# A change to a kernel

A Trainium2 kernel in raw Bass. Each change is traced through the code before it is run; then its result is given, and at the end why.

## The inputs

From the reference program:

~~~python
kernel_name = 'mk_gnn_resnorm_d4_gnn_r32_f1d2d3'
~~~

The reference program's inputs, by name, type and shape:

~~~text
x: float32 [3125, 64]
src: int32 [100000]
dst: int32 [100000]
edge_type_32: int32 [100000]
L0_gnn_W1a: float32 [64, 128]
L0_gnn_b1a: float32 [128]
L0_gnn_W1b: float32 [128, 128]
L0_gnn_b1b: float32 [128]
L0_gnn_W2a: float32 [128, 128]
L0_gnn_b2a: float32 [128]
L0_gnn_W2b: float32 [128, 64]
L0_gnn_b2b: float32 [64]
L1_gnn_relation_emb: float32 [32, 64]
L1_gnn_W: float32 [128, 64]
L2_gnn_W: float32 [64, 64]
L2_gnn_att_src: float32 [64]
L2_gnn_att_dst: float32 [64]
L2_gnn_bias: float32 [64]
L2_gnn_W_ih: float32 [192, 64]
L2_gnn_W_hh: float32 [192, 64]
L2_gnn_b_ih: float32 [192]
L2_gnn_b_hh: float32 [192]
L3_gnn_W0: float32 [3, 64, 128]
L3_gnn_b0: float32 [128]
L3_gnn_W1: float32 [3, 128, 128]
L3_gnn_b1: float32 [128]
L3_gnn_W2: float32 [3, 128, 128]
L3_gnn_b2: float32 [128]
L3_gnn_W3: float32 [3, 128, 64]
L3_gnn_b3: float32 [64]
L3_gnn_ln_g: float32 [3, 128]
L3_gnn_ln_b: float32 [3, 128]
~~~

## The kernel

This version passes the check below. Parts that the changes do not touch are left out, as marked.

~~~python
import numpy as np
from contextlib import ExitStack
import concourse.bass as bass
from concourse import mybir
F32, F16 = mybir.dt.float32, mybir.dt.float16
I32, I16, U32 = mybir.dt.int32, mybir.dt.int16, mybir.dt.uint32
ALU = mybir.AluOpType
ACT = mybir.ActivationFunctionType
AXX = mybir.AxisListType.X
P = 128
N, D, E, NREL = 3125, 64, 100000, 32
NB = -(-N // P)
NPAD = NB * P
NT = -(-E // P)
TG = 4
NG = -(-NT // TG)
TP = NG * TG
RB = -(-NT // P)
LAST = E - (NT - 1) * P
# ... lines 20 to 25 stand in the diff
LO = 2048.0
BIG = 1.0e30
EPS = 1e-5
SLOPE = 0.2
class Line:
    def __init__(self, sem, step=1):
        self.sem, self.step, self.n = sem, step, 0
    def mark(self, ins):
        ins.then_inc(self.sem, self.step)
        self.n += self.step
        return (self, self.n)
class Program:
    def __init__(self, nc, ctx):
        self.nc, self.ctx = nc, ctx
        self.pe, self.dve, self.act, self.pool, self.sp = nc.tensor, nc.vector, nc.scalar, nc.gpsimd, nc.sync
# ... lines 41 to 47 left out
    def line(self, name, step=1):
        self.lines.append(Line(self.ctx.enter_context(self.nc.semaphore(name)), step))
        return self.lines[-1]
    def dma_line(self, name):
        return self.line(name, 16)
    def after(self, eng, *points):
        for pt in points:
            if pt is None:
                continue
            line, n = pt
            key = (id(eng), id(line))
            if self.waited.get(key, 0) < n:
                eng.wait_ge(line.sem, n)
                self.waited[key] = n
    def meet(self, engines=None):
        for eng in engines or self.engines:
            self.after(eng, *[(l, l.n) for l in (self.v, self.a, self.t, self.g) if l.n])
    def V(self, ins):
        return self.v.mark(ins)
    def A(self, ins):
        return self.a.mark(ins)
    def T(self, ins):
        return self.t.mark(ins)
    def G(self, ins):
        return self.g.mark(ins)
    def VV(self, ins):
        pt = self.v.mark(ins)
        self.after(self.dve, pt)
        return pt
# ... lines 77 to 80 left out
    cst.iota = sb("iota", [P, 256], F32)
    cst.pcol = sb("pcol", [P, 1], F32)
    cst.iota16 = sb("iota16", [P, NB * WIN], F16)
    cst.ident = sb("ident", [P, P], F32)
    cst.ident16 = sb("ident16", [P, P], F16)
    cst.ones = sb("ones", [P, P], F32)
# ... lines 87 to 101 left out
    done = []
    for blk in range(RB):
        bank = psum[blk % 2]
# ... lines 105 to 111 left out
def load_row(p, eng, row, least, most):
    return p.nc.values_load_multi_w_load_instructions(
        row, engines=[eng.engine], min_val=least, max_val=most,
        skip_runtime_bounds_check_because="the walk's steps stay in range by how they are counted")[1]
# ... lines 116 to 155 left out
def load_edges(p, sb, cst, dram, io):
    raws = {}
    for name, pad in (("src", NPAD), ("dst", NPAD), ("edge_type_32", 0)):
# ... lines 159 to 161 left out
        rest = NT - 1 - full
        p.after(p.sp, z)
        p.sp.dma_start(raw[:, 0:RB - 1, :], dram[name][0:full * P].rearrange("(b q c) -> q b c", q=P, c=P)).then_inc(io.sem, 16)
        p.sp.dma_start(raw[0:rest, RB - 1, :], dram[name][full * P:(NT - 1) * P].rearrange("(q c) -> q c", c=P)).then_inc(io.sem, 16)
        p.sp.dma_start(raw[rest:rest + 1, RB - 1, 0:LAST], dram[name][(NT - 1) * P:E].rearrange("(q c) -> q c", q=1)).then_inc(io.sem, 16)
# ... lines 167 to 171 left out
def rank_edges(p, sb, more, cst, psum, dram, A_arena, S):
    dve, pe, act, pool, sp = p.dve, p.pe, p.act, p.pool, p.sp
    io = p.dma_line("edges_in")
# ... lines 175 to 188 left out
        at = wr.mark(sp.dma_start(dram["rows16"][m].rearrange("(b q c) -> q b c", q=P, c=P), rows16[:, m, :, :]))
    S.pads = p.dma_line("pads")
# ... lines 191 to 225 left out
    arena = A_arena
# ... lines 227 to 229 left out
    before = arena[:, 2 * n_h:4 * n_h].bitcast(F32).rearrange("b (a k) -> b a k", a=NB)
    CH = 8
    chunks = TP // CH
    shared = sb("one_b_place_t", [P, 2 * CH * P], F32)
    one_b = shared[:, 0:CH * P * 3 // 2].bitcast(F16).rearrange("q (r t b) -> q r t b", r=3, t=CH)
    tally, total = [psum[0], psum[1]], psum[2]
    evac = []
# ... lines 237 to 280 left out
    rows = sb("rows", [P, 2, 2, CH * P], I16)
# ... lines 282 to 292 left out
    ranked, matched, looked, scat = [], [], [], p.dma_line("sorted_out")
# ... lines 294 to 310 left out
    def finish(c):
# ... lines 312 to 319 left out
        pt = p.V(dve.scalar_tensor_tensor(S.place[:, k0:k0 + CH], lo_i[:, :], float(NT), hi_i[:, :], ALU.mult, ALU.add))
# ... lines 321 to 341 left out
    return scat
def build_adjacency(p, sb, cst, psum, A, S):
    dve, pe, act = p.dve, p.pe, p.act
    A4 = A[:, :, :].rearrange("b a (j w) -> b a j w", w=WIN)
    table = schedule(p, sb, cst, psum, p.dma_line("walk_a"), S.win, TGA, ASTEPS, (TGA, 1), "_a")
    p.meet([dve, act, pe])
    RING = 3
    one_b = sb("src_hot", [P, RING, TGA, P], F16)
    one_c = sb("cell_hot", [P, RING, TGA, NB * WIN], F16)
# ... lines 351 to 387 stand in the diff
            if 0 <= it - lag < n:
                stage(it - lag)
def split(p, x, hi, lo, rest, ready):
    p.after(p.act, ready)
    p.after(p.dve, ready)
    c = p.A(p.act.activation(hi, x, ACT.Copy))
    p.after(p.dve, c)
    d = p.V(p.dve.tensor_tensor(rest, x, hi, ALU.subtract))
    p.after(p.act, d)
    return p.A(p.act.activation(lo, rest, ACT.Copy, scale=LO))
def gather_block(p, A, parts, J, bank, itself=None):
    w = parts.shape[2]
# ... lines 400 to 414 left out
def layer_norm(p, x, out, work, stat, f, eps=EPS, gain=None, shift=None):
    dve = p.dve
    nb = x.shape[1]
    mean, var = stat[:, 0, 0:nb], stat[:, 1, 0:nb]
    wide = lambda s: s.unsqueeze(2).to_broadcast([P, nb, f])
    p.VV(dve.tensor_reduce(mean, x, axis=AXX, op=ALU.add))
    p.VV(dve.tensor_scalar(mean, mean, 1.0 / f, None, ALU.mult))
    c = p.VV(dve.tensor_tensor(out, x, wide(mean), ALU.subtract))
    p.after(p.act, c)
    p.after(dve, p.A(p.act.activation(work, out, ACT.Square)))
    p.VV(dve.tensor_reduce(var, work, axis=AXX, op=ALU.add))
    v = p.VV(dve.tensor_scalar(var, var, 1.0 / f, eps, ALU.mult, ALU.add))
    rsqrt(p, var, stat[:, 2, 0:nb], stat[:, 3, 0:nb], v)
    c = p.VV(dve.tensor_tensor(out, out, wide(var), ALU.mult))
    if gain is not None:
# ... lines 430 to 436 stand in the diff
    R = 2
    low = sb("low" + tag, [P, R, w], F32)
    z = sb("z" + tag, [P, R, w], F32)
    zt = sb("zt" + tag, [w, R, P], F32)
    mid = sb("mid" + tag, [hid, R, P], F32)
    pt = {k: [None] * NB for k in ("z", "zt", "mid", "out", "gather", "turn", "first", "second")}
    def gather(i):
        bank = psum[i % 2]
        if i >= R:
            p.after(pe, pt["z"][i - R])
        pt["gather"][i] = gather_block(p, A, parts, i, bank, cst.ident16[:, :])
# ... lines 448 to 456 left out
        bank = psum[2 + i % 2]
# ... lines 458 to 465 left out
    def first(i):
        bank = psum[4 + i % 2]
        p.after(pe, pt["zt"][i])
        if i >= R:
            p.after(pe, pt["mid"][i - R])
        pt["first"][i] = p.T(pe.matmul(bank[0:hid, 0:P], wa, zt[:, i % R, :], start=True, stop=True))
        p.after(act, pt["first"][i])
        if i >= R:
            p.after(act, pt["second"][i - R])
        pt["mid"][i] = p.A(act.activation(mid[:, i % R, :], bank[0:hid, 0:P], ACT.Relu, bias=ba))
    def second(i):
# ... lines 477 to 485 stand in the diff
def layer_gin(p, sb, cst, psum, dram, A, x):
    dve, act = p.dve, p.act
# ... lines 488 to 499 stand in the diff
    res = parts1[:, :, :].bitcast(F32)
    scrap = parts2[:, :, 0:P].bitcast(F32)
    h = sb("gin_h", [P, 2, P], F32)
    rest = sb("gin_rest", [P, 2, P], F32)
# ... lines 504 to 529 stand in the diff
CH1 = 16
WRING = 5
BACK = 6
ROW = D + NREL
def to_lines(p, cst, psum, cols, work, scratch_line, line, ready):
    p.after(p.pe, ready, (p.a, p.a.n))
    copied = []
    for blk in range(RB):
        bank = psum[blk % 2]
# ... lines 539 to 545 left out
    full, rest = RB - 1, NT - (RB - 1) * P
    line.mark(p.sp.dma_start(scratch_line[0:full * P * P].rearrange("(b q c) -> q b c", q=P, c=P), work[:, 0:full, :]))
    return line.mark(p.sp.dma_start(scratch_line[full * P * P:NT * P].rearrange("(q c) -> q c", c=P), work[0:rest, full, :]))
def to_columns(p, cst, psum, scratch_line, work, cols, line, ready):
    full, rest = RB - 1, NT - (RB - 1) * P
    p.after(p.sp, ready)
    line.mark(p.sp.dma_start(work[:, 0:full, :], scratch_line[0:full * P * P].rearrange("(b q c) -> q b c", q=P, c=P)))
    got = line.mark(p.sp.dma_start(work[0:rest, full, :], scratch_line[full * P * P:NT * P].rearrange("(q c) -> q c", c=P)))
    p.after(p.pe, got, (p.a, p.a.n))
    copied = []
    for blk in range(RB):
        bank = psum[blk % 2]
# ... lines 558 to 564 left out
def carried_scan(p, cst, psum, wall, any_wall, x, out, tmp, carry, backward):
    dve, pe = p.dve, p.pe
    turn = (lambda ap: ap[:, ::-1]) if backward else (lambda ap: ap)
    last = 0 if backward else NT - 1
# ... lines 569 to 575 left out
    row = (lambda k: carry[0:1, k, ::-1]) if backward else (lambda k: carry[0:1, k, :])
# ... lines 577 to 588 left out
def sorted_edges(p, cst, psum, dram, carve, first, S, scat):
    dve, sp = p.dve, p.sp
    io = p.dma_line("sorted_in")
    p.after(sp, (scat, scat.n), (S.pads, S.pads.n))
    pair = first("sorted_pair", [P, NT, 2], I32)
    got = io.mark(sp.dma_start(pair, dram["sorted"].rearrange("(q k) c -> q k c", q=P)))
    S.src_f, S.typ_f = carve("sorted_src", [P, TP], F32), carve("sorted_type", [P, TP], F32)
    S.dst_i = carve("sorted_dst", [P, TP], I32)
    tmp_i = first("tmp_i", [P, TP], I32)
    S.first_a = first("sorted_block", [P, TP], F32)
# ... lines 599 to 615 left out
    at = to_lines(p, cst, psum, S.src_f, work, dram["src_line"][1:NT * P + 1], line, e)
    p.after(sp, at)
    near = first("near", [P, 3, NT], F32)
    for m in range(3):
        at = line.mark(sp.dma_start(near[:, m, :], dram["src_line"][m:m + NT * P].rearrange("(q k) -> q k", q=P)))
    p.after(dve, at)
    S.begin, S.end = carve("begin", [P, NT], F32), carve("end", [P, NT], F32)
    S.any_begin, S.any_end = carve("any_begin", [P, 2], F32), carve("any_end", [P, 2], F32)
# ... lines 624 to 629 left out
def attention_hop(p, carve0, cst, psum, dram, S, scores_w, x, ent, h_in, hop):
    dve, pe, act, pool, sp = p.dve, p.pe, p.act, p.pool, p.sp
# ... lines 632 to 637 left out
    second = carver(carve0[0], carve.at())
    rows = second("table_rows", [P, NB, ROW], F32)
    ht = second("ht", [D, 2, P], F32)
    turned, copied, made, evac = [], [], [], []
# ... lines 642 to 650 left out
    def score(i):
# ... lines 652 to 670 left out
    src_hot = third("src_hot", [P, 2, TG, P], F32)
    src_turned = third("src_turned", [P, 2, TG * P], F32)
    g_hot = third("g_hot", [P, TG, NREL], F32)
    g_pick = third("g_pick", [P, TG, NREL], F32)
    g_sum = third("g_sum", [P, TG], F32)
    tails = [p.dma_line(f"tails{i}{tag}") for i in range(3)]
    kept = [p.dma_line(f"kept{i}{tag}") for i in range(3)]
    chunks = -(-NT // CH1)
    taken, spilled = [], []
    p.V(dve.memset(own, 0.0))
    p.VV(dve.memset(raw[:, NT:TP], 0.0))
# ... lines 682 to 689 stand in the diff
        r = i % 2
        if i >= 2:
            p.after(dve, turned_at[i - 2])
        p.VV(dve.tensor_scalar(src_rel[:, r], S.src_f[:, bass.ds(at_g[i], TG)], cst.blockcol[:, bass.ds(at_j[i], 1)], None, ALU.subtract))
        hot_at.append(p.V(dve.tensor_tensor(src_hot[:, r], src_rel[:, r].unsqueeze(2).to_broadcast([P, TG, P]),
                                            cst.iota[:, 0:P].unsqueeze(1).to_broadcast([P, TG, P]), ALU.is_equal)))
# ... lines 696 to 723 left out
        p.VV(dve.tensor_reduce(g_sum, g_pick, axis=AXX, op=ALU.add))
# ... lines 725 to 727 left out
    for c in range(chunks):
# ... lines 729 to 731 left out
        for t in range(n):
            at = tails[r].mark(pool.indirect_dma_start(ring[:, r, t, :], None, dram["table"],
# ... lines 734 to 756 left out
    at = to_lines(p, cst, psum, raw, work, dram["line"], line, c)
    p.after(sp, at)
    at = line.mark(sp.dma_start(lines[:, 0, :], dram["line"].rearrange("(q k) -> q k", q=P)))
# ... lines 760 to 766 left out
    at = line.mark(sp.dma_start(dram["line"].rearrange("(q k) -> q k", q=P), lines[:, 1, :]))
    weight = raw
# ... lines 769 to 772 left out
    W1 = D + 1
    acc = third("acc", [P, NB, 2 * W1], F32)
    got = third("got", [P, BACK, TG, W1], F32)
    weighed = third("weighed", [P, WRING, TG, W1], F32)
    parts = third("weighed_parts", [P, WRING, TG, 2 * W1], F16)
    src_rel = third("src_rel2", [P, WRING, TG], F32)
    src_hot = third("src_hot2", [P, WRING, TG, P], F16)
    p.V(dve.memset(acc, 0.0))
    ones_at = p.V(dve.memset(got[:, :, :, D:W1], 1.0))
    back = [p.dma_line(f"back{i}{tag}") for i in range(BACK)]
    for l in kept:
        p.after(sp, (l, l.n))
    p.after(sp, (S.pads, S.pads.n), ones_at)
# ... lines 786 to 806 stand in the diff
        related.append(p.V(dve.tensor_scalar(src_rel[:, r], S.src_f[:, bass.ds(at_g[i], TG)], cst.blockcol[:, bass.ds(at_j[i], 1)], None, ALU.subtract)))
    def hot(i):
        r = i % WRING
        p.after(dve, related[i])
# ... lines 811 to 822 stand in the diff
    def halve(i):
        r = i % WRING
        p.after(pool, high_at[i])
        rest_at.append(p.G(pool.tensor_tensor(weighed[:, r], weighed[:, r], parts[:, r, :, 0:W1], ALU.subtract)))
        p.after(act, rest_at[i])
        low_at.append(p.A(act.activation(parts[:, r, :, W1:2 * W1], weighed[:, r], ACT.Copy, scale=LO)))
    def sum_up(i):
        r = i % WRING
        bank = psum[i % 4]
        p.after(pe, hot_at[i], low_at[i])
        if i >= 4:
            p.after(pe, added[i - 4])
        for t in range(TG):
            m = pe.matmul(bank[:, 0:2 * W1], src_hot[:, r, t, :], parts[:, r, t, :], start=(t == 0), stop=(t == TG - 1))
        summed.append(p.T(m))
    def add(i):
        p.after(dve, summed[i], *added[i - 1:i])
        row = acc[:, bass.ds(at_j[i], 1), :].rearrange("b o c -> b (o c)")
# ... lines 841 to 857 left out
    p.VV(dve.tensor_reduce(norm[:, 1, :], square, axis=AXX, op=ALU.add))
    v = p.VV(dve.tensor_scalar(norm[:, 1, :], norm[:, 1, :], 1e-24, None, ALU.max))
    rsqrt(p, norm[:, 1, :], norm[:, 2, :], norm[:, 3, :], v)
    if hop == 0:
        p.VV(dve.tensor_tensor(ent, part, norm[:, 1, :].unsqueeze(2).to_broadcast([P, NB, D]), ALU.mult))
    else:
        p.VV(dve.tensor_tensor(part, part, norm[:, 1, :].unsqueeze(2).to_broadcast([P, NB, D]), ALU.mult))
        p.VV(dve.scalar_tensor_tensor(ent, x[:, :, :], 0.5, ent, ALU.mult, ALU.add))
        p.VV(dve.scalar_tensor_tensor(part, ent, 0.5, part, ALU.mult, ALU.add))
# ... lines 867 to 877 stand in the diff
    p.meet()
    sorted_edges(p, cst, psum, dram, S_carve, carver(arena, region), S, scat)
    S.walk = schedule(p, keep, cst, psum, p.dma_line("walk_b"), S.first_a, TG, BSTEPS, (TG, 1), "_b")
    scores_w = keep("scores_w", [D, 2 * NREL], F32)
    first = carver(arena, region)
    w_in, rel_in = first("w_in", [D, 2, D], F32), first("rel_in", [NREL, D], F32)
    w_t, rel_t = first("w_t", [D, 2, D], F32), first("rel_t", [D, NREL], F32)
    p.meet()
    line = p.dma_line("relation_in")
    line.mark(sp.dma_start(w_in, dram["L1_gnn_W"].rearrange("(m i) j -> i m j", m=2)))
    at = line.mark(sp.dma_start(rel_in, dram["L1_gnn_relation_emb"]))
    p.after(pe, at)
    for m in range(2):
        pe.transpose(psum[m][0:D, 0:D], w_in[:, m, :], cst.ident[0:D, 0:D])
    t = p.T(pe.transpose(psum[2][0:D, 0:NREL], rel_in, cst.ident[0:NREL, 0:NREL]))
    p.after(act, t)
    for m in range(2):
        p.A(act.activation(w_t[:, m, :], psum[m][0:D, 0:D], ACT.Copy))
    c = p.A(act.activation(rel_t, psum[2][0:D, 0:NREL], ACT.Copy))
    p.after(pe, c)
    for m in range(2):
        t = p.T(pe.matmul(psum[3 + m][0:D, 0:NREL], w_t[:, m, :], rel_t, start=True, stop=True))
    p.after(act, t)
    for m in range(2):
        p.A(act.activation(scores_w[:, m * NREL:(m + 1) * NREL], psum[3 + m][0:D, 0:NREL], ACT.Copy))
    p.meet()
    ent = keep("ent", [P, NB, D], F32)[:, :, :]
    cst.blockcol = keep("blockcol", [P, NB], F32)
    cst.comes_in = keep("comes_in", [P, 1], F32)
    p.V(dve.tensor_scalar(cst.blockcol[:, :], cst.iota[:, 0:NB], float(P), None, ALU.mult))
# ... lines 908 to 925 stand in the diff
    p.meet([dve, act, pe, p.sp, p.pool])
def spread_rows(p, cst, psum_bank, diag, col, n, free, diag_free):
    p.after(p.dve, *diag_free)
    for j in range(n):
        c = p.V(p.dve.tensor_scalar(diag[:, j, :], cst.ident[:, :], col[:, j:j + 1], None, ALU.mult))
    p.after(p.pe, c, *free)
# ... lines 932 to 938 stand in the diff
    xw = sb("gat_xw", [P, NB, D + 1], F32)
# ... lines 940 to 948 stand in the diff
        xt = st.enter_context(p.nc.sbuf_tensor("gat_xt", [D, 2, P], F32))
        prod = st.enter_context(p.nc.sbuf_tensor("gat_prod", [P, NB, D], F32))
        turned, copied, multiplied, kept = [], [], [], []
        def turn(i):
            if i >= 2:
                p.after(pe, copied[i - 2])
            turned.append(p.T(pe.transpose(psum[i % 2][0:D, 0:P], x[:, i, :], cst.ident[:, :])))
            p.after(act, turned[-1])
            if i >= 2:
                p.after(act, multiplied[i - 2])
            copied.append(p.A(act.activation(xt[:, i % 2, :], psum[i % 2][0:D, 0:P], ACT.Copy)))
        def multiply(i):
            p.after(pe, ready, copied[i])
            if i >= 2:
                p.after(pe, kept[i - 2])
            multiplied.append(p.T(pe.matmul(psum[2 + i % 2][:, 0:D], xt[:, i % 2, :], w_in[:, :], start=True, stop=True)))
            p.after(dve, multiplied[-1])
            kept.append(p.V(dve.tensor_copy(xw[:, i, 0:D], psum[2 + i % 2][:, 0:D])))
        lagged(NB, [turn, multiply])
# ... lines 968 to 979 stand in the diff
            run = low[:, c % 2, 0:w]
            if c >= 2:
# ... lines 982 to 995 stand in the diff
            for j in range(nb):
                m = pe.transpose(psum[c % 2][:, j * P:(j + 1) * P], low[:, c % 2, j * P:(j + 1) * P], cst.ident[:, :])
            turned.append(p.T(m))
            p.after(dve, turned[-1])
            reduced.append(p.V(dve.tensor_reduce(score[:, 2, c * CW:c * CW + nb], psum[c % 2][:, 0:w].rearrange("q (j m) -> q j m", m=P), axis=AXX, op=ALU.min)))
        p.after(dve, reduced[-1])
# ... lines 1002 to 1051 stand in the diff
        r = k % R
        p.after(pe, weight_at[k])
        if a == 0 and c >= 2:
            p.after(pe, evac[c - 2])
        for j in range(nb):
            m = pe.matmul(psum[(c % 2) * CW + j][:, 0:D + 1], z[:, r, j * P:(j + 1) * P], xw[:, a, :], start=(a == 0), stop=(a == NB - 1))
        summed.append(p.T(m))
        if a == NB - 1:
            p.after(act, summed[-1])
# ... lines 1061 to 1067 stand in the diff
    p.VV(p.dve.tensor_scalar(low, low, -1.0, None, ALU.add))
    return p.VV(p.dve.scalar_tensor_tensor(out, x, 0.0, low, ALU.max, ALU.add))
def gru_gate(p, sb, cst, psum, dram, x, gat):
    dve, pe, act = p.dve, p.pe, p.act
    G3 = 3 * D
    bias = sb("gat_bias", [P, D], F32)
    w_in = sb("gru_w_in", [G3 // 2, 2, 2, D], F32)
# ... lines 1075 to 1079 left out
    io = p.dma_line("gru_weights")
    io.mark(p.sp.dma_start(bias[:, :], dram["L2_gnn_bias"].unsqueeze(0).to_broadcast([P, D])))
    for m, name in enumerate(("ih", "hh")):
        io.mark(p.sp.dma_start(w_in[:, m, :, :], dram["L2_gnn_W_" + name].rearrange("(s q) d -> q s d", s=2)))
        ready = io.mark(p.sp.dma_start(w_t[D:D + 1, m, :], dram["L2_gnn_b_" + name].unsqueeze(0)))
    ones = p.V(dve.memset(ht[D:D + 1, :, :, :], 1.0))
# ... lines 1086 to 1097 left out
    h_at = elu(p, h, h, new[:, :, :])
    p.after(pe, h_at, wt_at)
    turned, copied, multiplied, taken = [], [], [], []
    inner = h
    def turn(i):
        bank = psum[i % 2]
# ... lines 1104 to 1112 left out
        bank = psum[2 + i % 2]
# ... lines 1114 to 1138 left out
    dve, pe, act, sp = p.dve, p.pe, p.act, p.sp
# ... lines 1140 to 1142 left out
    b_all = sb("cheb_b", [P, G3W], F32)
# ... lines 1144 to 1147 left out
    cst.dinv = [root[:, i, :] for i in range(5)]
# ... lines 1149 to 1168 left out
        parts = narrow if layer == 0 else broad
# ... lines 1170 to 1175 left out
        ready = weights.mark(sp.dma_start(gain[:, 1, :], dram["L3_gnn_ln_b"][layer:layer + 1].to_broadcast([P, P])))
# ... lines 1177 to 1184 left out
    ready = weights.mark(sp.dma_start(b_all[:, 0:D], b.unsqueeze(0).to_broadcast([P, D])))
    parts = [carver(r)("parts", [P, NB, 2 * D], F16) for r in part_room]
# ... lines 1187 to 1190 left out
    res, work = whole[0][:, :, 0:D], whole[1][:, :, 0:D]
# ... lines 1192 to 1199 left out
    summed = gather_block(p, A, parts, i, bank)
    p.after(p.act, summed, *t_free)
    low = p.A(p.act.activation(t, bank[:, w:2 * w], ACT.Copy, scale=cst.dinv[column + 1][:, i:i + 1]))
# ... lines 1203 to 1208 left out
    turned = rings("turned", [P, 2, 2, P], F32)
# ... lines 1210 to 1212 left out
        gathered, turns, copied, multiplied, evac, halves = [], [], [], [], [], []
# ... lines 1214 to 1274 left out
    low = work[:, 0:n, :]
# ... lines 1276 to 1281 left out
        p.VV(dve.tensor_reduce(stat[0], x, axis=AXX, op=ALU.add))
# ... lines 1283 to 1288 left out
        p.VV(dve.tensor_reduce(stat[1], low, axis=AXX, op=ALU.add))
# ... lines 1290 to 1318 left out
def cheb_last(p, rings, cst, psum, A, y, parts, w_now, b_all, ready):
# ... lines 1320 to 1322 left out
    turned = rings("turned", [P, 2, P], F32)
# ... lines 1324 to 1333 left out
    turns, copied, multiplied, evac, halves = [], [], [], [], []
# ... lines 1335 to 1337 left out
        bank = psum[2 + i % 2]
# ... lines 1339 to 1346 left out
        bank = psum[4 + i % 2]
# ... lines 1348 to 1362 left out
    halves = []
    summed, scaled_at = [], []
# ... lines 1365 to 1376 left out
    last, added = [], []
    def second(i):
# ... lines 1379 to 1384 left out
def carver(arena, start=0):
    at = [start]
# ... lines 1387 to 1396 left out
    carve.at = lambda: at[0]
    return carve
def build(nc, dram, out):
    with ExitStack() as ctx:
        p = Program(nc, ctx)
        cst, S = Names(), Names()
        def room(stack):
            return lambda name, shape, dt: stack.enter_context(nc.sbuf_tensor(name, shape, dt))
        sb = room(ctx)
        psum = [ctx.enter_context(nc.psum_tensor(f"bank{i}", [P, 512], F32)) for i in range(8)]
        arena = sb("adjacency", [P, NB * NPAD], F16)
        A = arena[:, :].rearrange("b (a n) -> b a n", a=NB)
        x_room = sb("x_nodes", [P, NB * D * 2], F16)
        x = carver(x_room)("x", [P, NB, D], F32)
        cst.stat = sb("stat", [P, 4, NB], F32)
        S.degree = sb("degree", [P, NB], F32)
        constants(p, sb, carver(arena), cst)
        with ExitStack() as early:
# ... lines 1415 to 1418 left out
            S.win, S.cell, S.src_b = [early_cols.enter_context(nc.sbuf_tensor("edge_" + n, [P, TP], F32))
                                      for n in ("window", "cell", "src_partition")]
            with ExitStack() as st:
                scat = rank_edges(p, room(st), carver(x_room), cst, psum, dram, arena, S)
            p.meet([p.dve, p.act, p.pe, p.sp])
            x_in = load_nodes(p, x, dram["x"])
            for e in (p.act, p.dve):
                p.after(e, x_in)
            p.A(p.act.memzero(arena[:, :]))
            p.meet([p.dve, p.act, p.pe, p.sp])
            with ExitStack() as st:
# ... lines 1430 to 1442 stand in the diff
def store(p, x, out):
    done = p.dma_line("result_out")
    done.mark(p.sp.dma_start(out[0:(NB - 1) * P].rearrange("(a b) d -> b a d", b=P), x[:, 0:NB - 1, :]))
    at = done.mark(p.sp.dma_start(out[(NB - 1) * P:N], x[0:N - (NB - 1) * P, NB - 1, :]))
    p.after(p.sp, at)
# ... lines 1448 to 1453 left out
def scratch(nc, dram):
    dram["rows16"] = nc.dram_tensor("dram_rows16", (2, RB * P * P), I16, kind="Internal").ap()
    dram["src_line"] = nc.dram_tensor("dram_src_line", (NT * P + 2,), F32, kind="Internal").ap()
    dram["line"] = nc.dram_tensor("dram_line", (NT * P,), F32, kind="Internal").ap()
    dram["table"] = nc.dram_tensor("dram_table", (NPAD, ROW), F32, kind="Internal").ap()
    dram["nodes"] = nc.dram_tensor("dram_nodes", (P, NB, D), F32, kind="Internal").ap()
    dram["kept"] = nc.dram_tensor("dram_kept", (P, TP * D), F32, kind="Internal").ap()
    dram["adjacency"] = nc.dram_tensor("dram_adjacency", (P, (NB - HELD) * NPAD), F16, kind="Internal").ap()
    dram["sorted"] = nc.dram_tensor("dram_sorted", (NT * P, 2), I32, kind="Internal").ap()
# ... lines 1463 to 1475 left out
    arrays, dram = {}, {}
# ... lines 1477 to 1479 left out
        dram[name] = nc.dram_tensor("in_" + name, a.shape, _mybir.dt.from_np(a.dtype), kind="ExternalInput").ap()
# ... lines 1481 to 1485 left out
~~~

## The check

Each version is built for the chip and then run in the instruction-level simulator with its race detector on. The run must end, and the outputs must be finite and agree with the reference within bounds. A version can fail by a data race, a semaphore race, a deadlock, NaN or inf, wrong values, a read of memory that it has not written, or a refusal by the build. The simulator fills memory that was never written with NaN and refuses most reads of bytes that still belong to an earlier tile.

## Change 1, to the kernel above

~~~diff
--- before.py
+++ after.py
@@ -20,6 +20,7 @@
 WIN = 16
 NWIN = NPAD // WIN
 TGA = 2
+AHEAD = 8
 NGA = -(-NT // TGA)
 ASTEPS = NGA + NWIN - 1
 BSTEPS = NG + NB - 1
@@ -351,37 +352,48 @@
     cell = sb("cell_in_window", [P, RING, TGA], F32)
     first_cell = sb("first_cell", [P, NWIN], F32)
     p.VV(dve.tensor_scalar(first_cell[:, :], cst.iota[:, 0:NWIN], float(NB * WIN), None, ALU.mult))
-    done, evac, hot = [], [], []
+    halves = [(0, NB // 2), (NB // 2, NB)]
+    done, evac, related, hot = [], [], [], []
     at_g, at_j, at_jp, at_ja = {}, {}, {}, {}
-    def mark_cells(i):
-        if i % 4 == 0:
-            n = min(4, ASTEPS - i)
-            for at, eng, m, most in ((at_g, dve, 0, TP - TGA), (at_j, dve, 1, NWIN - 1), (at_jp, pe, 1, NWIN - 1), (at_ja, act, 1, NWIN - 1)):
+    def relate(i):
+        if i % AHEAD == 0:
+            n = min(AHEAD, ASTEPS - i)
+            for at, eng, m, most in ((at_g, dve, 0, TP - TGA), (at_j, dve, 1, NWIN - 1), (at_jp, pe, 1, NWIN - 1),
+                                     (at_ja, act, 1, NWIN - 1)):
                 at.update(zip(range(i, i + n), load_row(p, eng, table[0:1, m, i:i + n], 0, most)))
-        r, g = i % RING, at_g[i]
         if i >= RING:
             p.after(dve, done[i - RING])
-        k = p.V(dve.tensor_scalar(cell[:, r, :], S.cell[:, bass.ds(g, TGA)], first_cell[:, bass.ds(at_j[i], 1)], None, ALU.subtract))
+        related.append(p.V(dve.tensor_scalar(cell[:, i % RING, :], S.cell[:, bass.ds(at_g[i], TGA)],
+                                             first_cell[:, bass.ds(at_j[i], 1)], None, ALU.subtract)))
+    def mark_cells(i):
+        r, g = i % RING, at_g[i]
         for t in range(TGA):
             p.V(dve.tensor_scalar(one_b[:, r, t, :], cst.iota16[:, 0:P], S.src_b[:, bass.ds(g, TGA)][:, t:t + 1], None, ALU.is_equal))
-        p.after(dve, k)
+        p.after(dve, related[i])
         for t in range(TGA):
             pt = p.V(dve.tensor_scalar(one_c[:, r, t, :], cst.iota16[:, 0:NB * WIN], cell[:, r, t:t + 1], None, ALU.is_equal))
         hot.append(pt)
     def add_edges(i):
         r = i % RING
-        cells = psum[r][:, 0:NB * WIN]
         p.after(pe, hot[i])
         if i >= RING:
-            p.after(pe, evac[i - RING])
-        for t in range(TGA):
-            pe.matmul(cells, one_b[:, r, t, :], one_c[:, r, t, :], start=(t == 0), stop=False)
-        if i:
-            p.after(pe, evac[i - 1])
-        done.append(p.T(pe.matmul(cells, cst.ident16[:, :], A4[:, :, bass.ds(at_jp[i], 1), :], start=False, stop=True)))
-        p.after(act, done[i])
-        evac.append(p.A(act.activation(A4[:, :, bass.ds(at_ja[i], 1), :], cells.rearrange("b (a o w) -> b a o w", w=WIN, o=1), ACT.Copy)))
-    lagged(ASTEPS, [mark_cells, add_edges])
+            p.after(pe, *evac[i - RING])
+        for h, (a0, a1) in enumerate(halves):
+            for t in range(TGA):
+                pe.matmul(psum[2 * r + h][:, 0:(a1 - a0) * WIN], one_b[:, r, t, :], one_c[:, r, t, a0 * WIN:a1 * WIN],
+                          start=(t == 0), stop=False)
+        copied = []
+        for h, (a0, a1) in enumerate(halves):
+            cells = psum[2 * r + h][:, 0:(a1 - a0) * WIN]
+            if i:
+                p.after(pe, evac[i - 1][h])
+            done_h = p.T(pe.matmul(cells, cst.ident16[:, :], A4[:, a0:a1, bass.ds(at_jp[i], 1), :], start=False, stop=True))
+            p.after(act, done_h)
+            copied.append(p.A(act.activation(A4[:, a0:a1, bass.ds(at_ja[i], 1), :],
+                                             cells.rearrange("b (a o w) -> b a o w", w=WIN, o=1), ACT.Copy)))
+        done.append(done_h)
+        evac.append(copied)
+    lagged(ASTEPS, [relate, mark_cells, add_edges])
 def lagged(n, stages):
     for it in range(n + len(stages) - 1):
         for lag, stage in enumerate(stages):
@@ -430,7 +442,7 @@
         p.VV(dve.tensor_tensor(out, out, gain.unsqueeze(1).to_broadcast([P, nb, f]), ALU.mult))
         c = p.VV(dve.tensor_tensor(out, out, shift.unsqueeze(1).to_broadcast([P, nb, f]), ALU.add))
     return c
-def gin_conv(p, sb, cst, psum, A, parts, wa, ba, wb, bb, finish, tag):
+def gin_conv(p, sb, cst, psum, A, parts, wa, ba, wb, finish, tag):
     pe, dve, act = p.pe, p.dve, p.act
     w = parts.shape[2] // 2
     hid, out_w = wa.shape[1], wb.shape[1]
@@ -477,9 +489,8 @@
         bank = psum[6 + i % 2]
         if i >= R:
             p.after(pe, pt["out"][i - R])
-        pe.matmul(bank[:, 0:out_w], cst.ones[0:1, :], bb, start=True, stop=False)
         p.after(pe, pt["mid"][i])
-        pt["second"][i] = p.T(pe.matmul(bank[:, 0:out_w], mid[:, i % R, :], wb, start=False, stop=True))
+        pt["second"][i] = p.T(pe.matmul(bank[:, 0:out_w], mid[:, i % R, :], wb, start=True, stop=True))
         pt["out"][i] = finish(i, bank[:, 0:out_w], pt["second"][i])
     lagged(NB, [gather, turn, first, second])
     return pt["out"][-1]
@@ -488,12 +499,12 @@
     w1a, w1b = sb("w1a", [D, P], F32), sb("w1b", [P, P], F32)
     w2a, w2b = sb("w2a", [P, P], F32), sb("w2b", [P, D], F32)
     bias = sb("gin_bias", [P, 2], F32)
-    brow = sb("gin_bias_row", [1, P + D], F32)
+    b_all = sb("gin_bias_all", [P, P + D], F32)
     io = p.dma_line("gin_weights")
     for dst, src in ((w1a[:, :], dram["L0_gnn_W1a"]), (w1b[:, :], dram["L0_gnn_W1b"]), (w2a[:, :], dram["L0_gnn_W2a"]),
                      (w2b[:, :], dram["L0_gnn_W2b"]), (bias[:, 0:1], dram["L0_gnn_b1a"].unsqueeze(1)),
-                     (bias[:, 1:2], dram["L0_gnn_b2a"].unsqueeze(1)), (brow[0:1, 0:P], dram["L0_gnn_b1b"].unsqueeze(0)),
-                     (brow[0:1, P:P + D], dram["L0_gnn_b2b"].unsqueeze(0))):
+                     (bias[:, 1:2], dram["L0_gnn_b2a"].unsqueeze(1)), (b_all[:, 0:P], dram["L0_gnn_b1b"].unsqueeze(0).to_broadcast([P, P])),
+                     (b_all[:, P:P + D], dram["L0_gnn_b2b"].unsqueeze(0).to_broadcast([P, D]))):
         ready = io.mark(p.sp.dma_start(dst, src))
     parts1 = sb("gin_parts1", [P, NB, 2 * D], F16)
     parts2 = sb("gin_parts2", [P, NB, 2 * P], F16)
@@ -504,26 +515,30 @@
     pt = split(p, x[:, :, :], parts1[:, :, 0:D], parts1[:, :, D:2 * D], scrap, None)
     p.after(p.pe, ready, pt)
     p.after(act, ready)
+    p.after(dve, ready)
     done = [None] * NB
     def finish1(i, bank, ready):
-        p.after(act, ready)
         if i >= 2:
             p.after(act, done[i - 2])
             p.after(dve, done[i - 2])
-        r = p.A(act.activation(h[:, i % 2, :], bank, ACT.Relu))
-        done[i] = split(p, h[:, i % 2, :], parts2[:, i, 0:P], parts2[:, i, P:2 * P], rest[:, i % 2, :], r)
+        p.after(dve, ready)
+        r = p.V(dve.tensor_tensor(rest[:, i % 2, :], bank, b_all[:, 0:P], ALU.add))
+        p.after(act, r)
+        h_at = p.A(act.activation(h[:, i % 2, :], rest[:, i % 2, :], ACT.Relu))
+        done[i] = split(p, h[:, i % 2, :], parts2[:, i, 0:P], parts2[:, i, P:2 * P], rest[:, i % 2, :], h_at)
         return r
     def finish2(i, bank, ready):
         p.after(dve, ready)
         return p.V(dve.tensor_tensor(res[:, i, :], bank, x[:, i, :], ALU.add))
     with ExitStack() as st:
         sub = lambda name, shape, dt: st.enter_context(p.nc.sbuf_tensor(name, shape, dt))
-        gin_conv(p, sub, cst, psum, A, parts1, w1a[:, :], bias[:, 0:1], w1b[:, :], brow[0:1, 0:P], finish1, "1")
+        gin_conv(p, sub, cst, psum, A, parts1, w1a[:, :], bias[:, 0:1], w1b[:, :], finish1, "1")
     p.meet([p.dve, p.act, p.pe, p.sp])
     with ExitStack() as st:
         sub = lambda name, shape, dt: st.enter_context(p.nc.sbuf_tensor(name, shape, dt))
-        gin_conv(p, sub, cst, psum, A, parts2, w2a[:, :], bias[:, 1:2], w2b[:, :], brow[0:1, P:P + D], finish2, "2")
+        gin_conv(p, sub, cst, psum, A, parts2, w2a[:, :], bias[:, 1:2], w2b[:, :], finish2, "2")
     p.meet([p.dve, p.act, p.pe, p.sp])
+    p.VV(dve.tensor_tensor(res[:, :, :], res[:, :, :], b_all[:, P:P + D].unsqueeze(1).to_broadcast([P, NB, D]), ALU.add))
     layer_norm(p, res[:, :, :], x[:, :, :], scrap, cst.stat, D)
     p.meet([p.dve, p.act, p.pe, p.sp])
 HELD = 18
@@ -682,8 +697,8 @@
     hot_at, turned_at, copied_at, looked, picked_at = [], [], [], [], []
     at_g, at_j, at_jp = {}, {}, {}
     def own_hot(i):
-        if i % 4 == 0:
-            n = min(4, BSTEPS - i)
+        if i % AHEAD == 0:
+            n = min(AHEAD, BSTEPS - i)
             at_g.update(zip(range(i, i + n), load_row(p, dve, S.walk[0:1, 0, i:i + n], 0, TP - TG)))
             at_j.update(zip(range(i, i + n), load_row(p, dve, S.walk[0:1, 1, i:i + n], 0, NB - 1)))
             at_jp.update(zip(range(i, i + n), load_row(p, pe, S.walk[0:1, 1, i:i + n], 0, NB - 1)))
@@ -786,21 +801,22 @@
     p.after(dve, (p.v, p.v.n))
     p.after(pool, (p.v, p.v.n), (p.a, p.a.n), (p.t, p.t.n))
     related, hot_at, back_at, weighed_at, high_at, rest_at, low_at, summed, added = [], [], [], [], [], [], [], [], []
-    at_g, at_j, at_gp, at_gs = {}, {}, {}, {}
+    at_g, at_j, at_gp, at_gs, at_ga = {}, {}, {}, {}, {}
     def fetch(i):
-        if i % 4 == 0:
-            n = min(4, BSTEPS - i)
+        if i % AHEAD == 0:
+            n = min(AHEAD, BSTEPS - i)
             at_gs.update(zip(range(i, i + n), load_row(p, sp, S.walk[0:1, 0, i:i + n], 0, TP - TG)))
         if i >= BACK:
-            p.after(sp, weighed_at[i - BACK])
+            p.after(sp, *weighed_at[i - BACK])
         back_at.append(back[i % BACK].mark(sp.dma_start(got[:, i % BACK, :, 0:D],
                        dram["kept"].rearrange("q (k d) -> q k d", d=D)[:, bass.ds(at_gs[i], TG), :])))
     def relate(i):
-        if i % 4 == 0:
-            n = min(4, BSTEPS - i)
+        if i % AHEAD == 0:
+            n = min(AHEAD, BSTEPS - i)
             at_g.update(zip(range(i, i + n), load_row(p, dve, S.walk[0:1, 0, i:i + n], 0, TP - TG)))
             at_j.update(zip(range(i, i + n), load_row(p, dve, S.walk[0:1, 1, i:i + n], 0, NB - 1)))
             at_gp.update(zip(range(i, i + n), load_row(p, pool, S.walk[0:1, 0, i:i + n], 0, TP - TG)))
+            at_ga.update(zip(range(i, i + n), load_row(p, act, S.walk[0:1, 0, i:i + n], 0, TP - TG)))
         r = i % WRING
         if i >= WRING:
             p.after(dve, summed[i - WRING])
@@ -811,12 +827,16 @@
         hot_at.append(p.V(dve.tensor_tensor(src_hot[:, r], src_rel[:, r].unsqueeze(2).to_broadcast([P, TG, P]),
                                             cst.iota[:, 0:P].unsqueeze(1).to_broadcast([P, TG, P]), ALU.is_equal)))
     def weigh(i):
-        r = i % WRING
+        r, b, m = i % WRING, i % BACK, TG - 1
         p.after(pool, back_at[i])
+        p.after(act, back_at[i])
         if i >= WRING:
             p.after(pool, low_at[i - WRING])
-        weighed_at.append(p.G(pool.tensor_tensor(weighed[:, r], got[:, i % BACK], weight[:, bass.ds(at_gp[i], TG)].unsqueeze(2).to_broadcast([P, TG, W1]), ALU.mult)))
-        p.after(act, weighed_at[i])
+            p.after(act, rest_at[i - WRING])
+        g = p.G(pool.tensor_tensor(weighed[:, r, 0:m], got[:, b, 0:m], weight[:, bass.ds(at_gp[i], TG)][:, 0:m].unsqueeze(2).to_broadcast([P, m, W1]), ALU.mult))
+        a = p.A(act.activation(weighed[:, r, m, :], got[:, b, m, :], ACT.Copy, scale=weight[:, bass.ds(at_ga[i], TG)][:, m:TG]))
+        weighed_at.append((g, a))
+        p.after(act, g, a)
         if i >= WRING:
             p.after(act, summed[i - WRING])
         high_at.append(p.A(act.activation(parts[:, r, :, 0:W1], weighed[:, r], ACT.Copy)))
@@ -867,11 +887,10 @@
         p.VV(dve.tensor_tensor(part, part, x[:, :, :], ALU.add))
         layer_norm(p, part, x[:, :, :], square, cst.stat, D)
     p.meet()
-def layer_attention(p, cst, psum, dram, arena, A, x, S, scat, outer):
+def layer_attention(p, cst, psum, dram, arena, A, x, S, scat, spill, outer):
     dve, pe, act, sp = p.dve, p.pe, p.act, p.sp
-    spill = p.dma_line("adjacency_spill")
     region = (HELD * NPAD)
-    p.after(sp, spill.mark(sp.dma_start(dram["adjacency"], arena[:, region:])))
+    p.after(sp, (spill, spill.n))
     carve = carver(arena, region)
     keep = outer
     S_carve = lambda n, s, d: keep(n, s, d)[:, :] if len(s) == 2 else keep(n, s, d)[:, :, :]
@@ -908,18 +927,16 @@
     p.meet()
     for hop in range(2):
         attention_hop(p, (arena, region), cst, psum, dram, S, scores_w[:, :], x, ent, x if hop == 0 else ent, hop)
-    p.after(sp, spill.mark(sp.dma_start(arena[:, region:], dram["adjacency"])))
-    p.after(pe, (spill, spill.n))
-    p.after(dve, (spill, spill.n))
-    p.after(act, (spill, spill.n))
+    return spill.mark(sp.dma_start(arena[:, region:], dram["adjacency"]))
 CW = 4
 CHUNKS = -(-NB // CW)
-def layer_gat(p, sb, cst, psum, dram, A, x):
+PEN = 5
+def layer_gat(p, sb, cst, psum, dram, A, x, restored):
     p_room = lambda st: (lambda name, shape, dt: st.enter_context(p.nc.sbuf_tensor(name, shape, dt)))
     dve, pe, act = p.dve, p.pe, p.act
     gat = sb("gat", [P, NB, D + 1], F32)
     with ExitStack() as st:
-        gat_attention(p, p_room(st), cst, psum, dram, A, x, gat)
+        gat_attention(p, p_room(st), cst, psum, dram, A, x, gat, restored)
     p.meet([dve, act, pe, p.sp, p.pool])
     with ExitStack() as st:
         gru_gate(p, p_room(st), cst, psum, dram, x, gat)
@@ -932,7 +949,7 @@
     for j in range(n):
         m = p.pe.matmul(psum_bank[:, j * P:(j + 1) * P], cst.ones[:, :], diag[:, j, :], start=True, stop=True)
     return p.T(m)
-def gat_attention(p, sb, cst, psum, dram, A, x, gat):
+def gat_attention(p, sb, cst, psum, dram, A, x, gat, restored):
     dve, pe, act, pool = p.dve, p.pe, p.act, p.pool
     w_in = sb("gat_w", [D, D], F32)
     att = sb("gat_att", [P, 2, D], F32)
@@ -940,9 +957,9 @@
     score = sb("gat_score", [P, 3, NB], F32)
     far = sb("gat_far", [P, 1], F32)
     io = p.dma_line("gat_weights")
-    io.mark(p.sp.dma_start(w_in[:, :], dram["L2_gnn_W"]))
-    io.mark(p.sp.dma_start(att[:, 0, :], dram["L2_gnn_att_src"].unsqueeze(0).to_broadcast([P, D])))
-    ready = io.mark(p.sp.dma_start(att[:, 1, :], dram["L2_gnn_att_dst"].unsqueeze(0).to_broadcast([P, D])))
+    io.mark(act.dma_start(w_in[:, :], dram["L2_gnn_W"]))
+    io.mark(act.dma_start(att[:, 0, :], dram["L2_gnn_att_src"].unsqueeze(0).to_broadcast([P, D])))
+    ready = io.mark(act.dma_start(att[:, 1, :], dram["L2_gnn_att_dst"].unsqueeze(0).to_broadcast([P, D])))
     p.V(dve.memset(far[:, :], BIG))
     p.V(dve.memset(xw[:, :, D:D + 1], 1.0))
     with ExitStack() as st:
@@ -968,12 +985,14 @@
         p.after(dve, ready, kept[-1])
         for m in range(2):
             p.VV(dve.tensor_tensor(prod[:, :, :], xw[:, :, 0:D], att[:, m, :].unsqueeze(1).to_broadcast([P, NB, D]), ALU.mult))
-            p.VV(dve.tensor_reduce(score[:, m, :], prod[:, :, :], axis=AXX, op=ALU.add))
+            p.after(pool, p.VV(dve.tensor_reduce(score[:, m, :], prod[:, :, :], axis=AXX, op=ALU.add)))
     p.meet([dve, act, pe])
+    for e in (act, pool, pe, dve):
+        p.after(e, restored)
     with ExitStack() as st:
-        pen = st.enter_context(p.nc.sbuf_tensor("gat_penalty", [P, 3, CW * P], F32))
+        pen = st.enter_context(p.nc.sbuf_tensor("gat_penalty", [P, PEN, CW * P], F32))
         low = st.enter_context(p.nc.sbuf_tensor("gat_low", [P, 2, CW * P], F32))
-        penalty, lowest, turned, reduced = [], [], [], []
+        lowest, turned, reduced = [], [], []
         for c in range(CHUNKS):
             nb = min(CW, NB - c * CW)
             w = nb * P
@@ -982,14 +1001,14 @@
                 p.after(dve, turned[c - 2])
             for a in range(NB):
                 k = c * NB + a
-                if k >= 3:
-                    p.after(act, lowest[k - 3])
-                penalty.append(p.A(act.activation(pen[:, k % 3, 0:w], A[:, a, c * CW * P:c * CW * P + w], ACT.Relu, scale=-BIG, bias=far[:, :])))
-                p.after(dve, penalty[-1])
+                if k >= PEN:
+                    p.after(act, lowest[k - PEN])
+                at = p.A(act.activation(pen[:, k % PEN, 0:w], A[:, a, c * CW * P:c * CW * P + w], ACT.Relu, scale=-BIG, bias=far[:, :]))
+                p.after(dve, at)
                 if a == 0:
-                    lowest.append(p.VV(dve.tensor_scalar(run, pen[:, k % 3, 0:w], score[:, 0, a:a + 1], None, ALU.subtract)))
+                    lowest.append(p.VV(dve.tensor_scalar(run, pen[:, k % PEN, 0:w], score[:, 0, a:a + 1], None, ALU.subtract)))
                 else:
-                    lowest.append(p.VV(dve.scalar_tensor_tensor(run, pen[:, k % 3, 0:w], score[:, 0, a:a + 1], run, ALU.subtract, ALU.min)))
+                    lowest.append(p.VV(dve.scalar_tensor_tensor(run, pen[:, k % PEN, 0:w], score[:, 0, a:a + 1], run, ALU.subtract, ALU.min)))
             p.after(pe, lowest[-1])
             if c >= 2:
                 p.after(pe, reduced[c - 2])
@@ -1002,50 +1021,59 @@
         p.VV(dve.tensor_scalar(score[:, 2, :], score[:, 2, :], -1.0, None, ALU.mult))
     p.meet([dve, act, pe])
     R = 3
-    rows = sb("gat_rows", [P, 2, 3, CW * P], F32)
+    minus = sb("gat_minus", [P, NB], F32)
+    rows = sb("gat_rows", [P, 2, 2, CW * P], F32)
     z = sb("gat_z", [P, R, CW * P], F32)
-    leaky = sb("gat_leaky", [P, R, CW * P], F32)
+    gap = sb("gat_gap", [P, R, CW * P], F32)
     diag = sb("gat_diag", [P, CW, P], F32)
+    p.after(act, p.VV(dve.tensor_scalar(minus[:, :], score[:, 0, :], -1.0, None, ALU.mult)))
+    c = p.VV(dve.tensor_tensor(score[:, 1, :], score[:, 1, :], score[:, 2, :], ALU.add))
+    p.VV(dve.tensor_scalar(score[:, 1, :], score[:, 1, :], 0.0, 1.0 - SLOPE, ALU.max, ALU.mult))
     steps = [(c, a) for c in range(CHUNKS) for a in range(NB)]
-    exp_at, weight_at, summed, chunk_rows, evac, diag_free = [], [], [], [], [], []
+    gap_at, exp_at, weight_at, summed, chunk_rows, evac, diag_free = [], [], [], [], [], [], []
     def rows_of(c):
         nb = min(CW, NB - c * CW)
         w = nb * P
-        col = lambda m: score[:, m, c * CW:c * CW + nb]
         banks = [psum[(c % 2) * CW], psum[(c % 2) * CW + 1]]
         free = [evac[c - 2]] if c >= 2 else []
-        for m, which in ((0, 1), (1, 2)):
-            t = spread_rows(p, cst, banks[m], diag, col(which), nb, free, diag_free[-1:])
+        for m, which in ((0, 2), (1, 1)):
+            t = spread_rows(p, cst, banks[m], diag, score[:, which, c * CW:c * CW + nb], nb, free, diag_free[-1:])
             diag_free.append(t)
         p.after(act, t)
-        p.A(act.activation(rows[:, c % 2, 0, 0:w], banks[0][:, 0:w], ACT.Copy))
-        t = p.A(act.activation(rows[:, c % 2, 1, 0:w], banks[1][:, 0:w], ACT.Copy))
-        p.after(dve, t)
+        if c >= 2:
+            p.after(act, exp_at[(c - 1) * NB - 1])
+        for m in range(2):
+            t = p.A(act.activation(rows[:, c % 2, m, 0:w], banks[m][:, 0:w], ACT.Copy))
         p.after(pe, t)
-        p.VV(dve.tensor_tensor(rows[:, c % 2, 2, 0:w], rows[:, c % 2, 0, 0:w], rows[:, c % 2, 1, 0:w], ALU.add))
-        chunk_rows.append(p.VV(dve.scalar_tensor_tensor(rows[:, c % 2, 2, 0:w], rows[:, c % 2, 2, 0:w], SLOPE, rows[:, c % 2, 2, 0:w], ALU.mult, ALU.max)))
+        chunk_rows.append(t)
+    def find_gap(k):
+        c, a = steps[k]
+        w = min(CW, NB - c * CW) * P
+        if k == 0:
+            rows_of(0)
+        if a == NB // 2 and c + 1 < CHUNKS:
+            rows_of(c + 1)
+        if k >= R:
+            p.after(act, exp_at[k - R], weight_at[k - R])
+        p.after(act, chunk_rows[c])
+        gap_at.append(p.A(act.activation(gap[:, k % R, 0:w], rows[:, c % 2, 0, 0:w], ACT.Relu, bias=minus[:, a:a + 1])))
     def exponent(k):
         c, a = steps[k]
         w = min(CW, NB - c * CW) * P
         r = k % R
-        if a == 0:
-            rows_of(c)
-        row = lambda m: rows[:, c % 2, m, 0:w]
         if k >= R:
             p.after(dve, summed[k - R])
-        p.VV(dve.scalar_tensor_tensor(z[:, r, 0:w], row(1), score[:, 0, a:a + 1], row(0), ALU.min, ALU.add))
-        if k >= R:
-            p.after(dve, weight_at[k - R])
-        p.VV(dve.scalar_tensor_tensor(leaky[:, r, 0:w], z[:, r, 0:w], SLOPE, z[:, r, 0:w], ALU.mult, ALU.max))
-        d = p.V(dve.tensor_tensor(leaky[:, r, 0:w], leaky[:, r, 0:w], row(2), ALU.subtract))
+        p.after(dve, gap_at[k])
+        p.VV(dve.scalar_tensor_tensor(z[:, r, 0:w], gap[:, r, 0:w], SLOPE, rows[:, c % 2, 1, 0:w], ALU.mult, ALU.add))
+        d = p.V(dve.tensor_tensor(gap[:, r, 0:w], gap[:, r, 0:w], z[:, r, 0:w], ALU.min))
         p.after(act, d)
-        exp_at.append(p.A(act.activation(leaky[:, r, 0:w], leaky[:, r, 0:w], ACT.Exp)))
+        exp_at.append(p.A(act.activation(gap[:, r, 0:w], gap[:, r, 0:w], ACT.Exp, scale=-1.0)))
     def weigh(k):
         c, a = steps[k]
         w = min(CW, NB - c * CW) * P
         r = k % R
         p.after(pool, exp_at[k])
-        weight_at.append(p.G(pool.tensor_tensor(z[:, r, 0:w], leaky[:, r, 0:w], A[:, a, c * CW * P:c * CW * P + w], ALU.mult)))
+        weight_at.append(p.G(pool.tensor_tensor(z[:, r, 0:w], gap[:, r, 0:w], A[:, a, c * CW * P:c * CW * P + w], ALU.mult)))
     def add_up(k):
         c, a = steps[k]
         nb = min(CW, NB - c * CW)
@@ -1061,7 +1089,7 @@
             for j in range(nb):
                 e = p.A(act.activation(gat[:, c * CW + j, :], psum[(c % 2) * CW + j][:, 0:D + 1], ACT.Copy))
             evac.append(e)
-    lagged(len(steps), [exponent, weigh, add_up])
+    lagged(len(steps), [find_gap, exponent, weigh, add_up])
 def elu(p, out, x, low):
     p.after(p.act, p.VV(p.dve.tensor_scalar(low, x, 0.0, None, ALU.min)))
     p.after(p.dve, p.A(p.act.activation(low, low, ACT.Exp)))
@@ -1430,13 +1458,15 @@
                 build_adjacency(p, room(st), cst, psum, A, S)
             p.meet([p.dve, p.act, p.pe, p.sp])
             early_cols.close()
+            spill = p.dma_line("adjacency_spill")
+            spill.mark(p.act.dma_start(dram["adjacency"], arena[:, HELD * NPAD:]))
             with ExitStack() as st:
                 layer_gin(p, room(st), cst, psum, dram, A, x)
         with ExitStack() as st:
-            layer_attention(p, cst, psum, dram, arena, A, x, S, scat, room(st))
+            restored = layer_attention(p, cst, psum, dram, arena, A, x, S, scat, spill, room(st))
         p.meet()
         with ExitStack() as st:
-            layer_gat(p, room(st), cst, psum, dram, A, x)
+            layer_gat(p, room(st), cst, psum, dram, A, x, restored)
         with ExitStack() as st:
             layer_cheb(p, room(st), cst, psum, dram, A, x_room, x, S.degree)
         store(p, x, out)
~~~

### Trace

1. Hunks in order.
 - `AHEAD = 8` is added.
 - `build_adjacency`: stages relate, mark_cells, add_edges; two half banks `psum[2 * r + h]`; `evac` holds pairs.
 - `gin_conv`: the bias matmul is dropped; `b_all` [P, 192] replaces `brow`; `finish1` adds on dve; `res` gets its bias later.
 - `own_hot`, `fetch`, `relate`: loads of 8 values.
 - `weigh`: tile 3 goes to act, `weighed_at` becomes a pair, `at_ga` is new.
 - `layer_attention`: the spill DMA moves earlier onto act, and the restore is returned unwaited.
 - GAT: weights load through act; `restored` is waited on; `pen` has 5 slots; the exponent is rewritten with `gap`, `minus`, 2 row planes and an early `rows_of`.
 - `build`: the spill is issued before `layer_gin`.

2. Adjacency banks. RING is 3, so r is 0..2 and the banks are 0..5. NB = 25 gives halves of 12 and 13 blocks, 192 and 208 fp32 columns, each inside a 512-column bank. Each half has its own bank, so neither start clears the other's bits. From i = 3, `p.after(pe, *evac[i - RING])` covers both banks.

3. Adjacency rings. In trip it, the calls are relate(it), mark_cells(it-1), add_edges(it-2). relate(3) needs `done[0]`, appended in trip 2. `done` keeps only half 1, but the Trainium skill's TensorE page says matmuls complete in program order, so half 0 is done too. mark_cells(3) writes `one_b` slot 0 after that same dve wait. Can the PE read a window being written? `evac[i - 1][h]` protects each half, and half h is written only after its own `done_h`. At i = 8, new registers are loaded while mark_cells(7) uses `at_g[7]`; these are distinct returned values, so nothing is overwritten by name. Register capacity is not printed.

4. GIN. `b_all` is filled by two DMAs on `io`, whose final count dve waits on through `p.after(dve, ready)`. `second` now has a single matmul with start=True, stop=True after `pt["mid"][i]`. `finish1` returns `r`, the dve read that frees the bank, and the PE waits on it two trips later. For i = 2, dve waits `done[0]` (the act read of `rest` slot 0), writes `rest`, act applies Relu into `h`, and split's dve subtraction waits `h_at` before overwriting `rest`. The bias precedes Relu. The second layer's bias is added to all of `res` after a meet, before the norm.

5. Spill. `p.act.dma_start(dram["adjacency"], arena[:, HELD * NPAD:])` follows a meet that contains act. GIN only reads A, so both sides read. Who may overwrite the region? The attention layer, where `p.after(sp, (spill, spill.n))` stands in the old wait's place, before sp issues the sorted input DMA. The dve follows through its waits on sp's DMAs as before. Counts: 16 after the spill, 32 after the restore, which sp issues having seen 16, so no increments mix.

6. Restore. It follows attention_hop's closing `p.meet()`. Its destination is the arena; turn, multiply and the score reductions touch `x`, `xw` and `prod`, not A. The first A read is the act penalty, after `for e in (act, pool, pe, dve): p.after(e, restored)`. Pool's later reads are covered by the same loop. The three GAT weight DMAs share `io` and dve and PE wait for all 48.

7. `weigh` reuse. At i = 5, act writes `weighed[:, 0, 3, :]`. Pool's read-write of step 0 is closed by `rest_at[0]`. Is act's own read in `low_at[0]` finished? With halve one lag behind weigh, act has waited for `rest_at[3]` in halve(3); pool issued that after `high_at[3]`, whose count on the act line is above `low_at[0]`. Closed. `high_at` waits on both g and a, so pool's subtraction sees both. `fetch` unpacks the pair before refilling `got`. For i = 0, the ones column of `got` reaches act through `ones_at`, sp and `back_at[0]`.

8. Does act see `weight` at i = 0? Pool has explicit waits on v, a and t; act has none beside them. If dve wrote `weight`, the v count in `ones_at` covers it through sp and the DMA. If act copied it out of PSUM in `to_columns`, the chain needs dve to have waited on that copy before the memsets. The memsets of `acc` go into carved room, which makes such a wait likely, but lines 769 to 772 are left out, so this stays an unproved residue. The scale is an fp32 [P, 1] operand, legal by the ScalarE page of the Trainium skill.

9. GAT penalty and space. `k % 5` is guarded by `lowest[k - 5]`. `pen` grows 4096 bytes, to 10240, with `low` 4096; that total, 14336, is below the old later phase's 12288 + 6144 + 6144 + 2048 = 26624. The new later phase is 4096 smaller less 100 for `minus`.

10. GAT arithmetic. With m the greatest neighbour score, s the source score, d the target score, u = d + m and g = max(m - s, 0), the old exponent is leaky(u - g) - leaky(u). Its negative for u > 0 is min(g, 0.8u + 0.2g); for u ≤ 0 it is 0.2g. The new code forms `rows` plane 1 = 0.8·max(u, 0), then min(g, 0.2g + plane 1): the same in both cases. `scale=-1.0` restores the sign. A column without neighbours has m near -1e30, giving g = 0 and exp = 1, multiplied by A = 0, finite as before.

11. GAT order. find_gap(3) needs `exp_at[0]` and `weight_at[0]`, issued in trips 1 and 2. exponent(3) runs in trip 4 and needs `summed[0]`, issued in trip 3. At chunk c, a = 12, `rows_of(c + 1)` uses the other parity's banks and waits `evac[c - 1]`; add_up is then at a = 9 of chunk c, so that entry exists. For row slot reuse at c = 2, `exp_at[24]` is the last of chunk 0, covering dve's reads of plane 1. The PE waits for the row copies before chunk c+1 accumulates there. The last chunk, c = 6, has nb = 1, w = 128 and calls no further rows. No engine waits on a later item of its own queue.

12. Weighing. No printed line produces a certain fault. The riskiest new access is act's read of `weight` in `weigh`, closed by `back_at[0]` following sp's wait on `ones_at`, provided the unseen lines order the column copies before dve's memset. Register pressure from eight-value loads is a smaller doubt. The forecast is a pass, with a data race as the leading alternative.

Verdict before the run: it passes the check (chance of passing: 80 in 100).

### Result

The version passed the check.

## Why change 1 passed

A near version was refused by the build:

~~~text
ValueError: I-57733: Engine Pool is invalid for TensorScalarPtr instruction. Must be DVE. A scalar_tensor_tensor runs only on the Vector engine (DVE), and the compiler refuses the program. Use nc.vector.scalar_tensor_tensor
  line 854, in attention_hop: lagged(BSTEPS, [fetch, relate_and_weigh, hot_and_halve, sum_up, add])
  line 392, in lagged: stage(it - lag)
  line 850, in relate_and_weigh: weigh(i)
  line 824, in weigh: weighed_at.append(p.G(pool.scalar_tensor_tensor(weighed[:, r], got[:, i % BACK], 1.0, weight[:, bass.ds(at_gp[i], TG)].unsqueeze(2).to_broadcast([P, TG, W1]), ALU.mult, ALU.mult)))
~~~

From that version to this one (the hunks that bear on the fault; 7 others are left out):

~~~diff
--- before.py
+++ after.py
@@ -818,10 +828,14 @@
                                             cst.iota[:, 0:P].unsqueeze(1).to_broadcast([P, TG, P]), ALU.is_equal)))
     def weigh(i):
-        r = i % WRING
+        r, b, m = i % WRING, i % BACK, TG - 1
         p.after(pool, back_at[i])
+        p.after(act, back_at[i])
         if i >= WRING:
             p.after(pool, low_at[i - WRING])
-        weighed_at.append(p.G(pool.scalar_tensor_tensor(weighed[:, r], got[:, i % BACK], 1.0, weight[:, bass.ds(at_gp[i], TG)].unsqueeze(2).to_broadcast([P, TG, W1]), ALU.mult, ALU.mult)))
-        p.after(act, weighed_at[i])
+            p.after(act, rest_at[i - WRING])
+        g = p.G(pool.tensor_tensor(weighed[:, r, 0:m], got[:, b, 0:m], weight[:, bass.ds(at_gp[i], TG)][:, 0:m].unsqueeze(2).to_broadcast([P, m, W1]), ALU.mult))
+        a = p.A(act.activation(weighed[:, r, m, :], got[:, b, m, :], ACT.Copy, scale=weight[:, bass.ds(at_ga[i], TG)][:, m:TG]))
+        weighed_at.append((g, a))
+        p.after(act, g, a)
         if i >= WRING:
             p.after(act, summed[i - WRING])
@@ -830,5 +844,5 @@
         r = i % WRING
         p.after(pool, high_at[i])
-        rest_at.append(p.G(pool.scalar_tensor_tensor(weighed[:, r], parts[:, r, :, 0:W1], -1.0, weighed[:, r], ALU.mult, ALU.add)))
+        rest_at.append(p.G(pool.tensor_tensor(weighed[:, r], weighed[:, r], parts[:, r, :, 0:W1], ALU.subtract)))
         p.after(act, rest_at[i])
         low_at.append(p.A(act.activation(parts[:, r, :, W1:2 * W1], weighed[:, r], ACT.Copy, scale=LO)))
@@ -979,31 +993,21 @@
         pen = st.enter_context(p.nc.sbuf_tensor("gat_penalty", [P, PEN, CW * P], F32))
         low = st.enter_context(p.nc.sbuf_tensor("gat_low", [P, 2, CW * P], F32))
-        low_pool = st.enter_context(p.nc.sbuf_tensor("gat_low_pool", [P, 2, CW * P], F32))
-        lowest, turned, reduced, merged = [], [], [], []
+        lowest, turned, reduced = [], [], []
         for c in range(CHUNKS):
             nb = min(CW, NB - c * CW)
             w = nb * P
-            runs = {pool: low_pool[:, c % 2, 0:w], dve: low[:, c % 2, 0:w]}
-            last = {pool: None, dve: None}
+            run = low[:, c % 2, 0:w]
             if c >= 2:
                 p.after(dve, turned[c - 2])
-                p.after(pool, merged[c - 2])
             for a in range(NB):
                 k = c * NB + a
-                eng = pool if a % 3 == 1 else dve
-                run, mark = runs[eng], p.G if eng is pool else p.V
                 if k >= PEN:
                     p.after(act, lowest[k - PEN])
                 at = p.A(act.activation(pen[:, k % PEN, 0:w], A[:, a, c * CW * P:c * CW * P + w], ACT.Relu, scale=-BIG, bias=far[:, :]))
-                p.after(eng, at, last[eng])
-                if last[eng] is None:
-                    ins = eng.tensor_scalar(run, pen[:, k % PEN, 0:w], score[:, 0, a:a + 1], None, ALU.subtract)
+                p.after(dve, at)
+                if a == 0:
+                    lowest.append(p.VV(dve.tensor_scalar(run, pen[:, k % PEN, 0:w], score[:, 0, a:a + 1], None, ALU.subtract)))
                 else:
-                    ins = eng.scalar_tensor_tensor(run, pen[:, k % PEN, 0:w], score[:, 0, a:a + 1], run, ALU.subtract, ALU.min)
-                last[eng] = mark(ins)
-                lowest.append(last[eng])
-            p.after(dve, last[pool], last[dve])
-            merged.append(p.V(dve.tensor_tensor(runs[dve], runs[dve], runs[pool], ALU.min)))
-            lowest[-1] = merged[-1]
+                    lowest.append(p.VV(dve.scalar_tensor_tensor(run, pen[:, k % PEN, 0:w], score[:, 0, a:a + 1], run, ALU.subtract, ALU.min)))
             p.after(pe, lowest[-1])
             if c >= 2:
~~~

The easiest place to break was the Pool work in `attention_hop`. `weigh` multiplies with `pool.tensor_tensor(weighed[:, r, 0:m], ...)` and `halve` subtracts with `pool.tensor_tensor(weighed[:, r], weighed[:, r], parts[:, r, :, 0:W1], ALU.subtract)`. The near version used `pool.scalar_tensor_tensor` in both, and the build stopped at the one in `weigh`: "Engine Pool is invalid for TensorScalarPtr instruction. Must be DVE". The rule comes from that message. The call in `halve` and the one in the penalty loop, where `eng` could be `pool`, would likely be refused too (not run separately). This version keeps the whole penalty minimum on `dve`.

The work moved off Pool brings an ordering risk, which printed lines close for the slots of `weighed` and `got`. The act engine multiplies tile 3 after `p.after(act, back_at[i])`, reuses a slot only after `rest_at[i - WRING]`, and `high_at` follows `p.after(act, g, a)`, so both producers of `weighed` are met. `fetch` refills `got` only after both points in `*weighed_at[i - BACK]`. The restored adjacency is waited for by act, pool, pe and dve before the first penalty reads `A`.

On a chip. No chip run of this version is shown, and a pass in the simulator leaves that open.

The trace in hindsight. The forecast was right. Steps 7 and 11 decided it: they followed the two producers of `weighed` and the GAT rings down to the closing waits. What the trace left untested is whether each Pool instruction is legal for its engine, the point on which the near version was refused; step 8 checked only the act scale operand. Step 8 rested on left-out lines about who writes `weight`; the pass shows that the simulator's race detector found no race there. The doubt in step 12 about registers for eight-value loads is settled for the build, which accepted them.

To carry over. When arithmetic is moved between engines, check each instruction form against its new engine (`scalar_tensor_tensor` is refused on Pool), and where two engines then fill one buffer, check that every consumer and every slot reuse waits for both.
